# A change to a kernel

A Trainium2 kernel in raw Bass. Each change is traced through the code before it is run; then its result is given, and at the end why.

## The inputs

The reference program's inputs, by name, type and shape:

~~~text
L0_attn_x: float32 [2, 2048, 256]
L0_attn_Wq: float32 [256, 256]
L0_attn_Wk: float32 [256, 256]
L0_attn_Wv: float32 [256, 512]
L0_attn_Wg: float32 [256, 512]
L0_attn_Wgk1: float32 [256, 16]
L0_attn_Wgk2: float32 [16, 256]
L0_attn_bgk2: float32 [256]
L0_attn_Wo: float32 [512, 256]
L0_attn_g_norm_weight: float32 [128]
L0_ffn_Wr: float32 [256, 8]
L0_ffn_W1: float32 [8, 256, 384]
L0_ffn_W2: float32 [8, 384, 256]
L0_ffn_W3: float32 [8, 256, 384]
L1_attn_ln_gamma: float32 [256]
L1_attn_ln_beta: float32 [256]
L1_attn_W_in: float32 [256, 1024]
L1_attn_conv_w: float32 [512, 1, 4]
L1_attn_conv_b: float32 [512]
L1_attn_A_log: float32 [16]
L1_attn_B_mat: float32 [16, 512]
L1_attn_C_mat: float32 [512, 16]
L1_attn_D_vec: float32 [512]
L1_attn_Wd: float32 [512, 512]
L1_attn_bd: float32 [512]
L1_attn_W_out: float32 [512, 256]
L1_ffn_Wq: float32 [2048, 256]
L1_ffn_keys: float32 [8, 128, 2, 128]
L1_ffn_W_in: float32 [512, 256]
L1_ffn_W_out: float32 [256, 512]
L1_ffn_in_a: float32 [4096, 256]
L1_ffn_in_b: float32 [4096, 512]
L1_ffn_out_a: float32 [4096, 512]
L1_ffn_out_b: float32 [4096, 256]
L2_attn_W_ret: float32 [256, 256]
L2_attn_b_ret: float32 [256]
L2_attn_ln1_scale: float32 [256]
L2_attn_ln1_bias: float32 [256]
L2_attn_W1: float32 [256, 1024]
L2_attn_b1: float32 [1024]
L2_attn_W2: float32 [1024, 256]
L2_attn_b2: float32 [256]
L2_attn_ln2_scale: float32 [256]
L2_attn_ln2_bias: float32 [256]
L2_ffn_k0: bool [512, 1024]
L2_ffn_k1: bool [1024, 1024]
L2_ffn_k2: bool [1024, 256]
L2_ffn_s0: float32 []
L2_ffn_s1: float32 []
L2_ffn_s2: float32 []
L3_attn_q_proj_weight: float32 [256, 256]
L3_attn_k_proj_weight: float32 [256, 256]
L3_attn_v_proj_weight: float32 [256, 256]
L3_attn_o_proj_weight: float32 [256, 256]
L3_ffn_theta: float32 [256, 256]
L3_ffn_phi: float32 [256, 256]
L3_ffn_theta_noise: float32 [256, 256]
L3_ffn_phi_noise: float32 [256, 256]
~~~

## The kernel

This version passes the check below. Parts that the changes do not touch are left out, as marked.

~~~python
from contextlib import ExitStack
import concourse.bass as bass
from concourse import mybir
ALU = mybir.AluOpType
ACT = mybir.ActivationFunctionType
F32 = mybir.dt.float32
F32R = mybir.dt.float32r
BF16 = mybir.dt.bfloat16
U32 = mybir.dt.uint32
I32 = mybir.dt.int32
U8 = mybir.dt.uint8
AX = mybir.AxisListType
T = 4096
# ... lines 14 to 19 left out
class Step:
    def __init__(self, sem, by=1):
        self.sem, self.by, self.n, self.at, self.known = sem, by, 0, {}, False
    def tick(self, *key):
        self.n += self.by
        self.at[key] = self.n
        return self.sem, self.by
    def has(self, *key):
        if not self.known or any(isinstance(k, int) and k < 0 for k in key):
            return self.sem, self.at.get(key, 0) if self.known else 0
        return self.sem, self.at[key]
    def now(self):
        return self.sem, self.n
    def total(self):
        return self.sem, max(self.at.values(), default=0)
class Stage:
    def __init__(self, sem, name):
        self.pe, self.dve, self.act, self.pool = (Step(sem(f"{name}_{e}")) for e in ("pe", "dve", "act", "pool"))
# ... lines 38 to 41 left out
        self.tiles, self.slot, self.before, self.empty = tiles, {}, {}, {}
# ... lines 43 to 49 left out
        self.slot[key], self.before[key], self.last[i] = i, self.last[i], key
# ... lines 51 to 57 left out
    def tile(self, *key):
        return self.tiles[self.slot.get(key, 0)]
    def emptied(self, step, *key):
        if (step, key) not in self.empty.setdefault(key, []):
            self.empty[key].append((step, key))
        return step.tick(*key)
class Mute:
    def then_inc(self, *_):
        return self
# ... lines 67 to 75 left out
    def wait_ge(self, sem, value):
        if self.eng is not None and value > self.seen.get(id(sem), 0):
            self.seen[id(sem)] = value
            self.eng.wait_ge(sem, value)
# ... lines 80 to 124 left out
def build(nc, d, out):
    ctx = ExitStack()
    with ctx:
# ... lines 128 to 130 left out
            def sb(name, shape, dt=F32):
                return stack.enter_context(nc.sbuf_tensor(name, shape, dt))
# ... lines 133 to 143 left out
        sb = alloc(ctx)
        PAIR = [ctx.enter_context(nc.psum_tensor(f"ps{i}", [128, 2, 512], F32)) for i in range(4)]
        PS = [PAIR[i // 2][:, i % 2, :] for i in range(8)]
# ... lines 147 to 154 left out
        K = stage("const")
# ... lines 156 to 160 left out
        def both(t, n):
            return t[:, :, n * BW:(n + 1) * BW]
        def sp_start(sp):
            for n in range(0, NB, 2):
                sp.dma_start(both(xT, n), both(d["x"], n)).then_inc(*XIN[n].tick("x"))
        def act_start(act):
            for n in range(1, NB, 2):
                act.dma_start(both(xT, n), both(d["x"], n)).then_inc(*XIN[n].tick("x"))
        def pool_start(pool):
            pool.memset(ident[:, :], 0.0).then_inc(*K.pool.tick("ident0"))
            pool.wait_ge(*K.pool.has("ident0"))
            pool.affine_select(out=ident[:, :], in_=ident[:, :], compare_op=ALU.not_equal, fill=1.0, base=0,
                               pattern=[[-1, 128]], channel_multiplier=1).then_inc(*K.pool.tick("ident"))
# ... lines 174 to 188 left out
        def pe_norm(pe, S, ps, key, src, ready, sq, rs, by_log=False):
# ... lines 190 to 206 left out
            for c in range(4):
                m = chain(pe, p[:, c * 128:(c + 1) * 128], [(rs[:, 4 + c:5 + c].broadcast_to([128, 128]), ident[:, :])])
            m.then_inc(*S.pe.tick(*key, "bc"))
        def dve_norm(dve, S, ps, key, src, xa, xa_free, rs, scale_bias=None, dst=None, dst_free=(), by_log=False):
# ... lines 211 to 213 left out
            dve.tensor_tensor(xa, src, p[:, None, :].broadcast_to([128, 2, BW]), ALU.subtract).then_inc(
# ... lines 215 to 223 left out
            dve.tensor_tensor(xa, xa, p[:, None, :].broadcast_to([128, 2, BW]), ALU.mult).then_inc(
# ... lines 225 to 232 left out
        def act_norm(act, S, ps, key, xa, sq, sq_free, rs, rs_free, keep_var=None, log_set=None):
# ... lines 234 to 250 left out
        def in_turn(gens, beside=None):
            beside = beside or iter(())
            for n in range(NB + 2):
# ... lines 254 to 258 left out
                if n > 1:
                    for _ in gens[n - 2]:
                        pass
                    next(beside, None)
                    next(beside, None)
            for _ in beside:
                pass
        def each_turn(gens):
            for n in range(NB + 2):
# ... lines 268 to 271 left out
                if n > 1:
                    for _ in gens[n - 2]:
                        pass
                yield
        def norm_all(S, ps, sqs, ready, xn):
            def pe_all(pe, beside=None):
                in_turn([pe_norm(pe, S, ps, (n,), both(xT, n), ready(n), sqs[n % 4], rstd[n % 4]) for n in range(NB)],
                        beside)
            def dve_all(dve, beside=None):
                in_turn([dve_norm(dve, S, ps, (n,), both(xT, n), both(xn, n), [], rstd[n % 4]) for n in range(NB)],
                        beside)
            def act_all(act, beside=None):
                in_turn([act_norm(act, S, ps, (n,), both(xn, n), sqs[n % 4], [S.pe.has(n - 4, "var")], rstd[n % 4],
                                  [S.pe.has(n - 4, "bc")]) for n in range(NB)], beside)
            return pe_all, dve_all, act_all
        def layer_end(eng, *names):
            for name in names:
                for step in stages[name].steps():
                    eng.wait_ge(*step.total())
            eng.wait_ge(XT.sem, max([v for k, v in XT.at.items() if k[0] in names], default=0))
        def layer0():
            TILES = 2 * T // 128 + 7
            NC = T // 128
            NXS, NGY = 6, 8
            ph = ExitStack()
            sb = alloc(ph)
            xn = sb("xn0", [128, 2, T])
# ... lines 299 to 309 left out
            S_ = sb("S", [128, 2, 128])
            Ss = sb("Ss", [128, 4, 128])
            U2 = sb("U2", [128, 2, 128])
            exa, exb = ([sb(f"{n_}{i}", [128, BW]) for i in range(2)] for n_ in ("exa", "exb"))
# ... lines 314 to 316 left out
            ebm, ebe, eem = (sb(n_, [128, 2, 4]) for n_ in ("ebm", "ebe", "eem"))
# ... lines 318 to 323 left out
            ioti = sb("ioti", [128, 128], I32)
            pioi = sb("pioi", [128, 1], I32)
            iot = sb("iot", [128, 128])
            pio = sb("pio", [128, 1])
            lg = sb("lg", [128, NC, 8])
            m8 = sb("m8", [128, NC, 8])
            ix = sb("ix", [128, NC, 8], U32)
# ... lines 331 to 333 left out
            inc = sb("inc", [128, 8, NC])
            pos = sb("pos", [128, 8, NC])
            tl, tinc, tb = (sb(n_, [128, 8, 1]) for n_ in ("tl", "tinc", "tb"))
            posf = sb("posf", [128, 2, NC])
            posu = sb("posu", [128, 2, NC], U32)
            fcmp = sb("fcmp", [128, TILES, 8])
# ... lines 340 to 348 stand in the diff
                return moe_[:, at:at + n]
            xs = [part(i * 256, 256) for i in range(NXS)]
            ys = [part((NXS + i) * 256, 256) for i in range(3)]
            xsT = [part((NXS + 3 + i) * 256, 256).rearrange("p (a b) -> p a b", a=2) for i in range(2)]
            sil, hT = ([part((NXS + 5 + k) * 256 + i * 384, 384).rearrange("p (a b) -> p a b", a=3) for i in range(2)] for k in (0, 3))
            ph.close()
            Gy = [[FW[i // 4][:, (2 * (i % 4) + s) * 256:(2 * (i % 4) + s + 1) * 256] for s in range(2)] for i in range(NGY)]
            xtok = [FW[c // 9][:, (c % 9) * 256:(c % 9 + 1) * 256] for c in range(NC)]
            F1 = [f[:, 0:768].rearrange("p (k c) -> p k c", k=2) for f in FW]
# ... lines 358 to 364 stand in the diff
            qh, kh = [QK[:, i, :] for i in range(2)], [QK[:, 2 + i, :] for i in range(2)]
            cv, dv = ([t_[:, :].rearrange("p (c t) -> p c t", c=4) for t_ in ts] for ts in (exa, exb))
            W0, ROWS = load("w0"), load("rows")
            XSL, FWL = [load(f"xs{i}") for i in range(NXS)], [load(f"fw{i}") for i in range(4)]
            YSO, GYL = [load(f"ys{i}") for i in range(3)], [load(f"gy{i}") for i in range(2 * NGY)]
            LN, AT, FF = stage("ln0"), stage("gla"), stage("moe")
            psa, psf = banks(PS[0:4]), banks(PS[4:8])
            sqs = [part(i * 1024, 1024).rearrange("p (a b) -> p a b", a=2) for i in range(4)]
            names = ("ln0", "gla", "moe")
            def x_ln(n):
                return LN.dve.has(n, "bc")
# ... lines 376 to 385 stand in the diff
                        next(gen)
                        yield pace
                for _ in gen:
                    yield paces[-1][1]
            def weave_layer(attn, experts):
                marks = 2 * NC // HOT
                paces = ((NB + 2, NORM), (NC // 2, ROUTE), (1, PLACES), (marks, MARKS), (BEFORE, FIRST), (2 * TILES - 1, TILE), (1, LAST))
                for _ in on_clock((START, in_steps(attn, (1, 1.0))), (0.0, in_steps(experts, *paces))):
                    pass
            def sp(sp):
                for t_, n_ in ((Wr, "Wr"), (W1g, "Wgk1"), (Wq, "Wq"), (Wk, "Wk"), (Wv, "Wv"), (Wg, "Wg"), (Wo, "Wo")):
                    sp.dma_start(t_[:, :, :], d[n_]).then_inc(*W0.tick(n_))
                sp.dma_start(W2g[:, :], d["Wgk2"]).then_inc(*W0.tick("Wgk2"))
                sp.dma_start(vec[:, :], d["vec0"]).then_inc(*W0.tick("vec0"))
                for k in range(4):
                    c, e = 9 * k, min(9 * k + 9, NC)
# ... lines 402 to 410 stand in the diff
            def pe_attn(pe):
                def low(n):
                    p = psa.fill("g16", n)
                    pe.wait_ge(*x_ln(n))
                    pe.wait_all(psa.freed("g16", n))
                    chain(pe, p[0:16, :], [(W1g[:, k, :], blk(xn, k, n)) for k in range(2)]).then_inc(*AT.pe.tick("g16", n))
# ... lines 417 to 434 left out
                def within(n, c):
                    cs = slice(c * 128, (c + 1) * 128)
# ... lines 437 to 445 left out
                    for h in (0, 2, 1, 3):
                        hs = slice(64 * (h % 2), 64 * (h % 2) + 64)
# ... lines 448 to 459 left out
                def outputs(n, c):
                    cs = slice(c * 128, (c + 1) * 128)
# ... lines 462 to 474 left out
                def mean(n, i):
                    p = psa.fill("ms", n, i)
                    pe.wait_ge(*AT.act.has("sq", n, i))
                    pe.wait_all(psa.freed("ms", n, i))
                    pe.matmul(p[:, :], onesm[:, :], rms[i % 2][:, :], start=True, stop=True).then_inc(*AT.pe.tick("ms", n, i))
# ... lines 480 to 486 left out
                pe.wait_ge(*W0.total())
# ... lines 488 to 537 left out
            def pe_route(pe):
                pe.wait_ge(*W0.total())
                for c in range(0, NC, 2):
                    if c % 8 == 0:
# ... lines 542 to 544 left out
                        pe.wait_all(psf.freed("gate", c // 8))
                    p = psf.fill("rows", c)
                    pe.wait_ge(*x_ln(c // 4))
                    pe.wait_all(psf.freed("rows", c))
# ... lines 549 to 559 left out
            def pe_moe(pe):
# ... lines 561 to 566 left out
                pe.wait_all(psf.freed("rank"))
# ... lines 568 to 572 left out
                pe.wait_all(psf.freed("tok"))
# ... lines 574 to 583 left out
                def columns(i):
                    p = psf.fill("xT", i)
                    pe.wait_ge(*XSL[i % NXS].has(i))
                    pe.wait_all(psf.freed("xT", i))
# ... lines 588 to 590 left out
                def up(i):
                    pe.wait_ge(*FF.act.has("xT", i))
                    pe.wait_ge(*FWL[i % 4].has(i))
                    for F_, what in ((F1, "h"), (F3, "g")):
                        p = psf.fill(what, i)
                        pe.wait_all(psf.freed(what, i))
# ... lines 597 to 600 left out
                def down(i):
                    p = psf.fill("y", i)
                    pe.wait_ge(*FF.dve.has("g", i))
                    pe.wait_all(psf.freed("y", i))
# ... lines 605 to 616 left out
                for c in range(0, NC, 2):
                    p = psf.fill("moe", c)
                    pe.wait_all(psf.freed("moe", c))
                    for i in range(2):
                        pe.wait_ge(*FF.dve.has("both", c + i))
# ... lines 622 to 624 left out
                        q.then_inc(*FF.pe.tick("moe", c + i))
# ... lines 626 to 629 left out
            def dve_attn(dve):
# ... lines 631 to 639 left out
                def decays(n, j):
                    dve.wait_ge(*AT.dve.has("gk", n, j))
                    dve.wait_ge(*AT.act.has("ln", n, j))
                    dve.tensor_tensor(exb[j][:, :], exb[j][:, :], exa[j][:, :], ALU.subtract).then_inc(*AT.dve.tick("sub", n, j))
# ... lines 644 to 648 left out
                    dve.tensor_tensor(dv[j], cv[j], cv[j][:, :, 63:64].broadcast_to([128, 4, 128]), ALU.subtract).then_inc(
# ... lines 650 to 671 left out
                def within(n, c):
# ... lines 673 to 678 left out
                    for hh in range(2):
                        dve.tensor_tensor(at[c % 2][:, hh:4:2, :], psa.tile("a", n, c, hh)[:, 0:256].rearrange("p (h t) -> p h t", h=2),
                                          tri01[:, :, :].broadcast_to([128, 2, 128]), ALU.mult).then_inc(
# ... lines 682 to 759 left out
            def dve_route(dve):
                def own():
                    dve.wait_ge(*FF.dve.now())
                for g in range(NC // 8):
                    cs = range(8 * g, 8 * g + 8)
                    for _ in range(4):
                        yield
                    dve.wait_ge(*FF.pe.has("gate", g))
                    dve.tensor_copy(lg[:, 8 * g:8 * g + 8, :].rearrange("p a b -> p (a b)"), psf.tile("gate", g)[:, 0:64]).then_inc(
                        *psf.emptied(FF.dve, "gate", g))
# ... lines 770 to 777 left out
                dve.tensor_tensor(w8[:, 0, :], m8[:, :, 1], m8[:, :, 0], ALU.subtract).then_inc(*FF.dve.tick("w0"))
# ... lines 779 to 781 left out
                for s in range(2):
                    i = dve.tensor_tensor(oh[s][:, :, :], iot[:, 0:8, None].broadcast_to([128, 8, NC]),
                                          ixf[:, s:s + 1, :].broadcast_to([128, 8, NC]), ALU.is_equal)
# ... lines 785 to 793 left out
            def dve_places(dve):
                def own():
                    dve.wait_ge(*FF.dve.now())
                p = psf.tile("rank")
# ... lines 798 to 805 left out
                dve.scalar_tensor_tensor(out=pos[:, :, :], in0=iot[:, None, 0:NC].broadcast_to(wide), scalar=128.0,
                                         in1=inc[:, :, NC - 1:NC].broadcast_to(wide), op0=ALU.mult, op1=ALU.is_lt).then_inc(
# ... lines 808 to 813 left out
                dve.tensor_tensor(tb[:, :, :], tinc[:, :, :], tl[:, :, :], ALU.subtract)
                dve.tensor_tensor(fcmp[:, :, :], tinc[:, :, 0][:, None, :].broadcast_to([128, TILES, 8]),
                                  iot[:, 0:TILES, None].broadcast_to([128, TILES, 8]), ALU.is_le).then_inc(*FF.dve.tick("fcmp"))
                dve.tensor_tensor(pflat, iflat, counts, ALU.subtract).then_inc(*FF.dve.tick("pos0"))
                own()
                dve.tensor_tensor(pflat, pflat, rank, ALU.add).then_inc(*psf.emptied(FF.dve, "rank"))
                own()
                dve.scalar_tensor_tensor(out=pos[:, :, :], in0=tb[:, :, :].broadcast_to(wide), scalar=128.0, in1=pos[:, :, :],
# ... lines 822 to 831 left out
                dve.tensor_copy(posu[:, :, :], posf[:, :, :]).then_inc(*FF.dve.tick("posu"))
                dve.tensor_reduce(fe[:, :], fcmp[:, :, :], AX.X, ALU.add).then_inc(*FF.dve.tick("fe"))
                own()
                dve.tensor_scalar(fe[:, :], fe[:, :], 7.0, 128.0, ALU.min, ALU.mult).then_inc(*FF.dve.tick("fe8"))
                own()
                dve.tensor_scalar(fidx[:, :], fe[:, :], pio[:, 0:1], None, ALU.add).then_inc(*FF.dve.tick("fidx"))
                hi, lo, flat = phi[:, :, 0], plo[:, :, 0], posf[:, :, :].rearrange("p s c -> p (s c)")
                dve.tensor_scalar(hi, flat, 1 / 128, 63.5 / 128, ALU.mult, ALU.subtract).then_inc(*FF.dve.tick("hi0"))
                own()
                dve.tensor_scalar(hi, hi, 12582912.0, None, ALU.add).then_inc(*FF.dve.tick("hi1"))
                own()
                dve.tensor_scalar(hi, hi, 12582912.0, None, ALU.subtract).then_inc(*FF.dve.tick("phi"))
# ... lines 844 to 846 left out
            def dve_moe(dve):
                yield from each_turn([dve_norm(dve, LN, psf, (n,), both(xT, n), both(xn, n), [], rstd[n % 4], by_log=True)
# ... lines 849 to 852 left out
                for b in range(2 * NC // HOT):
                    ms = slice(b * HOT, (b + 1) * HOT)
                    dve.wait_ge(*FF.dve.has("plo"))
                    dve.wait_ge(*FF.pe.has("marks", b - 2))
                    dve.tensor_tensor(hi1[b % 2], iot[:, None, 0:TILES].broadcast_to([128, HOT, TILES]),
                                      phi[:, ms, :].broadcast_to([128, HOT, TILES]), ALU.is_equal).then_inc(*FF.dve.tick("hi", b))
                    dve.tensor_tensor(lo1[b % 2], iot[:, None, :].broadcast_to([128, HOT, 128]),
# ... lines 860 to 866 stand in the diff
                    dve.wait_ge(*FF.pe.has("y", i))
                    dve.tensor_copy(ys[i % 3][:, :], psf.tile("y", i)[:, 0:256]).then_inc(*psf.emptied(FF.dve, "y", i))
                for i in range(TILES):
                    dve.wait_ge(*FF.pe.has("y", i - 2))
                    dve.wait_ge(*FF.act.has("h", i))
                    dve.wait_ge(*FF.pe.has("g", i))
                    dve.tensor_tensor(hT[i % 2][:, :, :].rearrange("p a b -> p (a b)"),
                                      sil[i % 2][:, :, :].rearrange("p a b -> p (a b)"), psf.tile("g", i)[:, 0:384],
                                      ALU.mult).then_inc(*psf.emptied(FF.dve, "g", i), )
# ... lines 876 to 879 left out
                result(TILES - 1)
                yield from delay(AFTER)
                for c in range(0, NC, 2):
                    for i in range(2):
                        G0, G1 = Gy[(c + i) % NGY]
                        dve.wait_ge(*FF.dve.has("wb"))
                        dve.wait_ge(*GYL[2 * ((c + i) % NGY)].has(c + i))
# ... lines 887 to 889 left out
                        dve.wait_ge(*GYL[2 * ((c + i) % NGY) + 1].has(c + i))
                        dve.scalar_tensor_tensor(out=G0[:, :], in0=G1[:, :], scalar=w8[:, 3, c + i:c + i + 1], in1=G0[:, :],
                                                 op0=ALU.mult, op1=ALU.add).then_inc(*FF.dve.tick("both", c + i))
                    dve.wait_ge(*FF.pe.has("moe", c + 1))
                    dve.wait_ge(*x_before(c // 4))
                    ts = slice(c * 128, (c + 2) * 128)
                    dve.tensor_tensor(xT[:, :, ts], xT[:, :, ts], psf.tile("moe", c)[:, :].rearrange("p (m t) -> p m t", m=2),
                                      ALU.add).then_inc(*x_add(psf, c // 4, "moe", c))
                    yield
            def dve(dve):
                dve.memset(onef[:, :], 1.0)
                dve.memset(Ss[:, :, :], 0.0).then_inc(*AT.dve.tick("Ss0"))
                dve.wait_ge(*FF.pool.has("iota"))
# ... lines 903 to 908 stand in the diff
            def ln_exp(act):
                if table.get("now") != LN_EXP:
                    act.preload_act_table_set(LN_EXP)
                table["now"] = LN_EXP
            def act_attn(act):
                def decays(n, j):
                    act.wait_ge(*AT.dve.has("q", n - 1, j))
                    act.wait_ge(*W0.total())
# ... lines 917 to 953 left out
                def roots(n, h):
                    ln_exp(act)
                    for i in (h, h + 1):
                        act.wait_ge(*AT.pe.has("ms", n, i))
                        act.activation(rms[i % 2][:, :], psa.tile("ms", n, i)[:, :], ACT.Ln, bias=epsc[:, 0:1], scale=2.0
                                       ).then_inc(*psa.emptied(AT.act, "ms", n, i))
                    for i in (h, h + 1):
                        act.wait_ge(*AT.act.has("ms", n, i))
# ... lines 962 to 1006 left out
            def act_route(act):
                for c in range(0, NC, 2):
                    act.wait_ge(*FF.pe.has("rows", c))
                    p = psf.tile("rows", c)
                    for i in range(2):
                        a = act.activation(xtok[c + i], p[:, i * 256:(i + 1) * 256], ACT.Copy)
                    a.then_inc(*psf.emptied(FF.act, "rows", c))
# ... lines 1014 to 1017 left out
            def act_moe(act):
                yield from each_turn([act_norm(act, LN, psf, (n,), both(xn, n), sqs[n % 4], [LN.pe.has(n - 4, "var")], rstd[n % 4],
                                               [LN.pe.has(n - 4, "bc")], log_set=ln_exp) for n in range(NB)])
                yield from act_route(act)
                yield from delay(2 * NC // HOT + 1 + BEFORE)
                def columns(i):
                    act.wait_ge(*FF.pe.has("g", i - 2))
                    act.wait_ge(*FF.pe.has("xT", i))
                    act.activation(xsT[i % 2][:, :, :].rearrange("p a b -> p (a b)"), psf.tile("xT", i)[:, 0:256],
                                   ACT.Copy).then_inc(*psf.emptied(FF.act, "xT", i))
                columns(0)
                for i in range(TILES):
                    if i + 1 < TILES:
# ... lines 1031 to 1034 left out
                    act.activation(sil[i % 2][:, :, :].rearrange("p a b -> p (a b)"), psf.tile("h", i)[:, 0:384],
                                   ACT.Silu).then_inc(*psf.emptied(FF.act, "h", i))
                    yield
                    yield
                yield from delay(AFTER)
                for _ in range(0, NC, 2):
# ... lines 1041 to 1045 left out
            def pool_moe(pool):
                def weights(i):
                    pool.wait_ge(*FF.pe.has("y", i - 4))
                    pool.indirect_dma_start(out=FW[i % 4][:, :], out_offset=None, in_=d["F"],
                                            in_offset=bass.IndirectOffsetOnAxis(ap=fidx[:, i:i + 1], axis=0),
                                            bounds_check=1023, oob_is_err=False).then_inc(*FWL[i % 4].tick(i))
                def rows(i):
                    pool.wait_ge(*FF.pe.has("xT", i - NXS))
                    pool.indirect_dma_start(out=xs[i % NXS], out_offset=None, in_=XR,
# ... lines 1055 to 1063 stand in the diff
                for i in range(3):
                    weights(i)
# ... lines 1066 to 1097 stand in the diff
                pool.affine_select(out=tri01[:, :, :], in_=tri01[:, :, :], compare_op=ALU.is_ge, fill=0.0, base=0,
                                   pattern=[[0, 1], [1, 128]], channel_multiplier=-1).then_inc(*FF.pool.tick("tri"))
                pool.memset(tris[:, :], 1.0).then_inc(*FF.pool.tick("tris1"))
                pool.wait_ge(*FF.pool.has("tris1"))
                pool.affine_select(out=tris[:, :], in_=tris[:, :], compare_op=ALU.is_ge, fill=0.0, base=-1,
                                   pattern=[[1, 128]], channel_multiplier=-1).then_inc(*FF.pool.tick("tris"))
                pool.memset(resm[:, :, :], 1.0).then_inc(*FF.pool.tick("resm1"))
                pool.wait_ge(*FF.pool.has("resm1"))
                pool.memset(resm[:, :, 0:1], 0.0).then_inc(*FF.pool.tick("resm"))
                pool.memset(cres[:, :, :], 1.0).then_inc(*FF.pool.tick("cres1"))
# ... lines 1108 to 1117 stand in the diff
            ph = ExitStack()
            sb = alloc(ph)
            xn = sb("xn1", [128, 2, T])
            GA, GB = sb("gathA", [128, 8, 768]), sb("gathB", [128, 8, 768])
            Wi = sb("mWi", [128, 2, 1024])
# ... lines 1123 to 1141 left out
            mi = sb("mi", [128, 16, 8], U32)
            mif = sb("mif", [128, 16])
            idx = [sb(f"idx{i}", [128, 8], U32) for i in range(3)]
# ... lines 1145 to 1162 left out
            GAT = [[load(f"g{half}{h}") for h in range(8)] for half in range(2)]
# ... lines 1164 to 1172 left out
            def sp(sp):
                sp.dma_start(WqK, d["pWq"]).then_inc(*W1K.tick("pWq"))
                sp.dma_start(keys, d["keys"]).then_inc(*W1K.tick("keys"))
                for t_, n_ in ((Wi, "mWi"), (Wd, "mWd"), (Wu, "mWo"), (Bm, "mB"), (cw, "mcw")):
                    sp.dma_start(t_[:, :, :], d[n_]).then_inc(*W1M.tick(n_))
                for t_, n_ in ((Cm, "mC"), (Al, "mA"), (vec, "vec1")):
                    sp.dma_start(t_[:, :], d[n_]).then_inc(*W1M.tick(n_))
                for t_, n_ in ((Pi, "pWi"), (Po, "pWo")):
                    sp.dma_start(t_[:, :, :], d[n_]).then_inc(*W1P.tick(n_))
                layer_end(sp, *names)
            def act_moments(act, n):
                yield from act_norm(act, LN, psm, (n,), both(xn, n), sqs[n % 4], [LN.pe.has(n - 4, "var")], root[n], [],
                                    keep_var=vars_[:, 4 * n:4 * n + 4])
            def pe_keys(pe):
                for _ in range(10):
                    yield
                pe.wait_ge(*W1K.total())
# ... lines 1190 to 1198 left out
            def act_keys(act):
                for _ in range(10):
# ... lines 1201 to 1207 left out
            def no_keys():
                for _ in range(18):
# ... lines 1210 to 1214 left out
            class Slots:
                def __init__(self):
                    self.now = 0
                def to(self, slot):
                    while self.now < slot:
                        self.now += 1
                        yield
            def pe_mamba(pe):
                pe.wait_ge(*W1M.total())
# ... lines 1224 to 1230 left out
                for n in range(NB):
# ... lines 1232 to 1235 left out
                    for c in range(4):
                        m = pe.matmul(p[:, c * 128:(c + 1) * 128], again[:, 4 * n + c:4 * n + c + 1].broadcast_to([128, 128]),
# ... lines 1238 to 1303 left out
            def pe_peer(pe):
                for t in range(2):
                    yield from pe_route(pe, t)
                def first_half(t):
# ... lines 1308 to 1314 left out
                    pe.wait_ge(*W1P.total())
                    pe.wait_all(psk.freed("hid", t))
                    chain(pe, p[:, :], [(xn[:, k, ts], Pi[:, k, :]) for k in range(2)]).then_inc(*PR.pe.tick("hid", t))
                def finish(t):
# ... lines 1319 to 1321 left out
                    for m in range(2):
                        ms = slice(m * 128, (m + 1) * 128)
# ... lines 1324 to 1357 left out
            def dve_mamba(dve):
# ... lines 1359 to 1379 left out
                dve.wait_ge(*W1M.total())
# ... lines 1381 to 1642 left out
            def act(act):
# ... lines 1644 to 1646 left out
                act.wait_ge(*W1M.total())
# ... lines 1648 to 1652 left out
            def gather(pool, half, t, h):
                pool.indirect_dma_start(out=(GA, GB)[half][:, h, :], out_offset=None, in_=d[f"tab{half}"],
                                        in_offset=bass.IndirectOffsetOnAxis(ap=idx[t % 3][:, h:h + 1], axis=0),
                                        bounds_check=4095, oob_is_err=False).then_inc(*GAT[half][h].tick(t))
            def pool(pool):
                pool.wait_ge(*LN.pe.total())
                pool.wait_ge(*SW.pe.total())
# ... lines 1660 to 1670 left out
        def layer2():
# ... lines 1672 to 1686 left out
            both_ = sb("both", [128, BW])
# ... lines 1688 to 1739 left out
            def dve_mean(dve, S, key, src, xa_, free):
                dve.wait_all(free)
                dve.wait_ge(*S.pe.has(*key, "mu"))
                dve.tensor_tensor(xa_, src, psr.tile(*key, "mu")[:, None, :].broadcast_to([128, 2, BW]), ALU.subtract).then_inc(
# ... lines 1744 to 1747 left out
            def dve_scale(dve, S, key, xa_, sq):
                dve.wait_ge(*S.act.has(*key, "rstd"))
                dve.tensor_tensor(xa_, xa_, sq[:, 0:1, :].broadcast_to([128, 2, BW]), ALU.mult).then_inc(*S.dve.tick(*key, "bc"))
# ... lines 1751 to 1774 left out
            def dve_signs0(dve):
                dve.wait_ge(*WK0.total())
                for k in range(2):
                    dve.tensor_tensor(K0[:, k, :], raw0[:, k, :], raw0[:, 2 + k, :], ALU.subtract).then_inc(*SG.dve.tick("K0", k))
            def dve_signs1(dve, ks):
                dve.wait_ge(*WK1.total())
                for k in ks:
                    dve.tensor_scalar(K1[:, k, :], raw[:, k, :], 2.0, -1.0, ALU.mult, ALU.add).then_inc(*SG.dve.tick("K1", k))
            def dve_signs2(dve):
                dve.wait_ge(*WK2.total())
# ... lines 1785 to 1790 left out
            def pe_reten(pe):
                def sig(n):
                    for m in range(2):
                        ms = slice(m * 128, (m + 1) * 128)
                        p = psr.fill("sig", n, m)
                        pe.wait_ge(*W2R.total())
                        pe.wait_ge(*x_ln(n))
                        pe.wait_all(psr.freed("sig", n, m))
                        chain(pe, p[:, :], [(Wr[:, k, ms], xr(k, n)) for k in range(2)]).then_inc(*RT.pe.tick("sig", n, m))
                sig(0)
                for n in range(NB):
# ... lines 1802 to 1806 left out
                    for m in range(9):
                        yield from at.to(AT["f"] + m // 2)
                        if m < 8:
                            ms = slice(m * 128, (m + 1) * 128)
# ... lines 1811 to 1848 left out
            def pe_binary(pe):
                for n in range(NB):
                    for m in range(8):
                        ms = slice(m * 128, (m + 1) * 128)
# ... lines 1853 to 1856 left out
                        chain(pe, p[:, :], [q for k in range(2) for q in pairs(K0[:, k, ms], xa[:, 0, k, :], xa[:, 1, k, :])]).then_inc(
# ... lines 1858 to 1860 left out
                    for m in range(9):
                        if m < 8:
                            ms = slice(m * 128, (m + 1) * 128)
# ... lines 1864 to 1892 left out
            def dve_reten(dve):
# ... lines 1894 to 1911 left out
                dve.tensor_tensor(W1l[:, :, :].rearrange("p a b -> p (a b)"), W1_,
                                  W1h[:, :, :].rearrange("p a b -> p (a b)").bitcast(F32), ALU.subtract).then_inc(*RT.dve.tick("W1"))
                for n in range(NB):
# ... lines 1915 to 1920 left out
                    if n == 0:
                        dve.wait_ge(*RT.act.has("W2"))
                        dve.tensor_tensor(W2l[:, :, :].rearrange("p a b -> p (a b)"), W2_,
                                          W2h[:, :, :].rearrange("p a b -> p (a b)").bitcast(F32), ALU.subtract).then_inc(*RT.dve.tick("W2"))
# ... lines 1925 to 1933 left out
                    def low(k):
                        dve.wait_ge(*RT.dve.has("n1", n, "out", k))
                        dve.wait_ge(*RT.act.has("n1", n, "high", k))
                        dve.tensor_tensor(sql[:, k, :], h_[:, k, :], sqh[:, k, :].bitcast(F32), ALU.subtract).then_inc(
# ... lines 1938 to 1944 left out
                    for m in range(8):
                        yield from at.to(AT["fl"] + m // 2)
                        dve.wait_ge(*RT.act.has("f", n, m))
                        dve.tensor_tensor(fr[m % 2][:, 1, :], bh[:, m % 2, :], fr[m % 2][:, 0, :].bitcast(F32), ALU.subtract).then_inc(
# ... lines 1949 to 1973 left out
                    dve.tensor_tensor(both(xT, n), both(xT, n), h_, ALU.add).then_inc(*x_add(None, n, "reten", n))
# ... lines 1975 to 2026 left out
            def act_reten(act):
# ... lines 2028 to 2034 left out
                act.wait_ge(*W2R.total())
                sig(0)
                act.wait_ge(*W2U.total())
                act.activation(W1h[:, :, :].rearrange("p a b -> p (a b)"), W1_, ACT.Copy).then_inc(*RT.act.tick("W1"))
                act.wait_ge(*W2D.total())
# ... lines 2040 to 2104 left out
            def pool(pool):
                def split_x(n):
                    pool.wait_ge(*BN.dve.has("xa", n))
                    pool.tensor_tensor(xa[:, 1, :, :], xr2(n), xa[:, 0, :, :].bitcast(F32), ALU.subtract).then_inc(
                        *BN.pool.tick("xa", n))
                split_x(0)
                for n in range(NB):
                    for m in range(8):
                        pool.wait_ge(*RT.dve.has("W1"))
                        pool.wait_ge(*BN.act.has("f1", n, m))
                        pool.tensor_tensor(f1[:, 1, m, :], fa[:, m % 3, :], f1[:, 0, m, :].bitcast(F32), ALU.subtract).then_inc(
# ... lines 2116 to 2118 left out
                    for m in range(8):
                        pool.wait_ge(*BN.dve.has("f2", n, m))
                        pool.tensor_tensor(f2[m % 2][:, 1, :], fa[:, (m + 2) % 3, :], f2[m % 2][:, 0, :].bitcast(F32),
                                           ALU.subtract).then_inc(*BN.pool.tick("f2", n, m))
                layer_end(pool, *names)
            return {"pe": pe, "dve": dve, "act": act, "pool": pool, "sp": sp}
        def layer3():
# ... lines 2126 to 2145 left out
            ms = [sb(f"ms{i}", [16, 128], F32R) for i in range(2)]
# ... lines 2147 to 2157 left out
            LN, WT, PH, PP, MN = stage("ln3"), stage("weights"), stage("phase"), stage("prep"), stage("attn")
# ... lines 2159 to 2161 left out
            def sp(sp):
# ... lines 2163 to 2167 left out
                for i, n_ in enumerate(("theta", "theta_noise", "phi", "phi_noise")):
                    sp.dma_start(th4[i][:, :, :], d[n_]).then_inc(*W3T.tick(n_))
                def result(n):
                    sp.wait_ge(*XT.has("attn", 4 * (n // 4) + 3, n % 4, 1))
                    sp.dma_start(both(out, n), both(xT, n)).then_inc(*OUT.tick(n))
# ... lines 2173 to 2185 left out
                def shift(j, n):
                    sp.wait_ge(*PP.dve.has("max", j, n))
                    for pr in range(2):
                        for hh in range(2):
                            row = QS[j % 2][64 * hh + 48:64 * hh + 49, pr, n * BW:(n + 1) * BW].bitcast(F32)
                            sp.dma_start(row.rearrange("o (q p) -> o q p", q=4),
                                         ms[n % 2][8 * pr + 4 * hh:8 * pr + 4 * hh + 4, :].bitcast(F32)).then_inc(
# ... lines 2193 to 2202 left out
                sp.wait_ge(*OUT.total())
# ... lines 2204 to 2246 left out
            def pe_phase(pe):
                for n in range(NB):
                    for m in range(2):
                        ms = slice(m * 128, (m + 1) * 128)
                        for i in range(2):
# ... lines 2252 to 2255 left out
                            chain(pe, p[:, :], [(TR[i][:, k, ms], blk(xn, k, n)) for k in range(2)]).then_inc(
# ... lines 2257 to 2281 left out
            def pe_prep(pe, j, n):
                Q, K = QS[j % 2], KS[j % 2]
# ... lines 2284 to 2308 left out
            def pe_main(pe, j, n, tail, v):
                g = j % 4
                Q, K = QS[j % 2], KS[j % 2]
# ... lines 2312 to 2363 left out
            def pe(pe):
                pe.wait_ge(*W3A.total())
                pe.wait_ge(*W3O.total())
# ... lines 2367 to 2373 left out
            def dve_start(dve):
                dve.memset(WoP[:, :, :], 0.0).then_inc(*WT.dve.tick("WoP0"))
                dve.tensor_copy(selS[:, :, :], ident[:, :].rearrange("p (j c) -> p j c", j=4)[:, :, 16:17].broadcast_to([128, 4, 32]))
                dve.wait_ge(*W3A.total())
                dve.tensor_scalar(WQK[:, :, :, 0:64], WQK[:, :, :, 0:64], 0.25, None, ALU.mult).then_inc(*WT.dve.tick("quarter"))
            def dve_weights(dve):
                for _ in range(6):
                    yield
                dve.wait_ge(*W3T.total())
                for i, (a0, b0, off) in enumerate(((0, 1, 0.25), (2, 3, 0.0))):
# ... lines 2384 to 2395 left out
                    dve.tensor_tensor(t1, t1, kf[:, 0, :, :], ALU.subtract).then_inc(*WT.dve.tick("t2", i))
# ... lines 2397 to 2603 left out
            def pool_main(pool, j):
# ... lines 2605 to 2609 left out
                    pool.tensor_tensor(On[:, :], osb[:, :], inv[:, :], ALU.mult).then_inc(*MN.pool.tick("on", j, n))
                for n in range(NQ):
                    if n:
                        divide(*preceding(j, n))
                    for kt in range(4 * n, 4 * n + 4):
                        off = (kt - 4 * n) * 128
                        for pr in range(2):
                            P_ = Pb[2 * (kt % 2) + pr][:, :, off:off + 128]
                            pool.wait_ge(*MN.act.has("s2", j, n, kt, pr, 1))
                            pool.affine_select(out=P_, in_=P_, compare_op=ALU.is_ge, fill=0.0, base=0, pattern=[[0, 2], [1, 128]],
                                               channel_multiplier=-1).then_inc(*MN.pool.tick("causal", j, n, kt, pr))
# ... lines 2621 to 2624 left out
            def pool(pool):
                pool.memset(past[:, :], 0.0).then_inc(*WT.pool.tick("past0"))
                pool.wait_ge(*WT.pool.has("past0"))
                pool.affine_select(out=past[:, 384:512], in_=past[:, 384:512], compare_op=ALU.is_ge, fill=NEG, base=0,
                                   pattern=[[-1, 128]], channel_multiplier=1).then_inc(*WT.pool.tick("past"))
# ... lines 2630 to 2664 left out
        for ring in rings:
# ... lines 2666 to 2669 left out
        def _(eng):
            pe_program(tensor_engine(nc, eng))
        @block.vector
        def _(eng):
            dve_program(vector_engine(nc, eng))
        @block.scalar
        def _(eng):
            act_program(scalar_engine(nc, eng))
        @block.gpsimd
        def _(eng):
            pool_program(pool_engine(nc, eng))
        @block.sync
        def _(eng):
# ... lines 2683 to 2696 left out
        return c(np.concatenate(cols, axis=1))
# ... lines 2698 to 2753 left out
~~~

## The check

Each version is built for the chip and then run in the instruction-level simulator with its race detector on. The run must end, and the outputs must be finite and agree with the reference within bounds. A version can fail by a data race, a semaphore race, a deadlock, NaN or inf, wrong values, a read of memory that it has not written, or a refusal by the build. The simulator fills memory that was never written with NaN and refuses most reads of bytes that still belong to an earlier tile.

## Change 1, to the kernel above

~~~diff
--- before.py
+++ after.py
@@ -340,9 +340,10 @@
             fe = sb("fe", [128, TILES])
             fidx = sb("fidx", [128, TILES], U32)
             plo, phi = (sb(n_, [128, 2 * NC, 1]) for n_ in ("plo", "phi"))
-            idi = sb("idi", [128, NC], I32)
-            idt = sb("idt", [128, NC, 1])
-            tok = sb("tok", [128, TILES], U32)
+            idi = sb("idi", [128, 2 * NC], I32)
+            idt = sb("idt", [128, 2 * NC, 1])
+            spare = sb("spare", [128, 1])
+            tok, slot = (sb(n_, [128, TILES], U32) for n_ in ("tok", "slot"))
             FW = [sb(f"FW{i}", [128, 2304]) for i in range(4)]
             moe_ = sb("moe", [128, 256 * (NXS + 2 + 3 + 3 + 3)])
             def part(at, n):
@@ -358,7 +359,7 @@
             F3 = [f[:, 768:1536].rearrange("p (k c) -> p k c", k=2) for f in FW]
             F2 = [f[:, 1536:2304].rearrange("p (k c) -> p k c", k=3) for f in FW]
             XR = nc.dram_tensor("x_rows", (T, 256), F32).ap()
-            YS = nc.dram_tensor("ys_sorted", (TILES * 128, 256), F32).ap()
+            YS = nc.dram_tensor("ys_slots", (2 * T + 128, 256), F32).ap()
             HOT = 8
             lo1, hi1 = ([part(at + i * HOT * n, HOT * n).rearrange("p (a b) -> p a b", a=HOT) for i in range(2)]
                         for at, n in ((0, 128), (2 * HOT * 128, TILES)))
@@ -376,10 +377,10 @@
             def delay(n):
                 for _ in range(n):
                     yield
-            BEFORE, AFTER = 12, 20
+            BEFORE, AFTER = 12, 8
             def tokens(c):
                 return xn[:, :, c * 128:(c + 1) * 128]
-            START, NORM, ROUTE, PLACES, MARKS, FIRST, TILE, LAST = 5.2, 1.7, 1.2, 4.0, 1.6, 0.8, 0.63, 1.1
+            START, NORM, ROUTE, PLACES, MARKS, FIRST, TILE, LAST = 5.2, 1.2, 0.8, 4.0, 1.0, 0.8, 0.63, 0.8
             def in_steps(gen, *paces):
                 for n, pace in paces:
                     for _ in range(n):
@@ -402,9 +403,14 @@
                     sp.wait_ge(*FF.act.has("rows", (e - 1) // 2 * 2))
                     sp.dma_start(XR[c * 128:e * 128, :].rearrange("(c p) k -> p c k", p=128),
                                  FW[k][:, 0:(e - c) * 256].rearrange("p (c k) -> p c k", k=256)).then_inc(*ROWS.tick(k))
-                for i in range(TILES):
-                    sp.wait_ge(*FF.dve.has("y", i))
-                    sp.dma_start(YS[i * 128:(i + 1) * 128, :], ys[i % 3][:, :]).then_inc(*YSO[i % 3].tick(i))
+                for y in YSO:
+                    sp.wait_ge(*y.total())
+                for c in range(NC):
+                    sp.wait_ge(*FF.pe.has("moe", c - NGY))
+                    sp.wait_ge(*FF.dve.has("both", c - NGY))
+                    for s in range(2):
+                        at_ = s * T + c * 128
+                        sp.dma_start(Gy[c % NGY][s], YS[at_:at_ + 128, :]).then_inc(*GYL[2 * (c % NGY) + s].tick(c))
                 layer_end(sp, *names)
             def back(n, c, by):
                 return divmod(4 * n + c - by, 4)
@@ -860,7 +866,16 @@
                                       plo[:, ms, :].broadcast_to([128, HOT, 128]), ALU.is_equal).then_inc(*FF.dve.tick("marks", b))
                     yield
                 dve.wait_ge(*FF.pe.has("marks", 2 * NC // HOT - 1))
-                dve.tensor_copy(tok[:, :], psf.tile("tok")[:, 0:TILES]).then_inc(*psf.emptied(FF.dve, "tok"))
+                places = psf.tile("tok")[:, 0:TILES]
+                dve.tensor_scalar(fe[:, :], places, T + 0.5, float(T), ALU.is_gt, ALU.mult).then_inc(*FF.dve.tick("second"))
+                dve.tensor_scalar(fcmp[:, :, 0], places, 0.5, spare[:, 0:1], ALU.is_lt, ALU.mult).then_inc(*FF.dve.tick("none"))
+                dve.wait_ge(*FF.dve.has("second"))
+                dve.scalar_tensor_tensor(out=fe[:, :], in0=places, scalar=-1.0, in1=fe[:, :], op0=ALU.add, op1=ALU.subtract).then_inc(
+                    *FF.dve.tick("token"))
+                dve.wait_ge(*FF.dve.has("token"))
+                dve.tensor_scalar(tok[:, :], fe[:, :], 0.0, None, ALU.max).then_inc(*FF.dve.tick("tok"))
+                dve.scalar_tensor_tensor(out=slot[:, :], in0=places, scalar=-1.0, in1=fcmp[:, :, 0], op0=ALU.add, op1=ALU.add).then_inc(
+                    *psf.emptied(FF.dve, "tok"))
                 yield from delay(BEFORE)
                 def result(i):
                     dve.wait_ge(*YSO[i % 3].has(i - 3))
@@ -903,6 +918,8 @@
                 dve.tensor_copy(iot[:, :], ioti[:, :])
                 dve.tensor_copy(idt[:, :, 0], idi[:, :])
                 dve.tensor_copy(pio[:, :], pioi[:, :]).then_inc(*FF.dve.tick("iot"))
+                dve.wait_ge(*FF.dve.has("iot"))
+                dve.tensor_scalar(spare[:, :], pio[:, :], 2 * T + 1.0, None, ALU.add).then_inc(*FF.dve.tick("spare"))
                 weave_layer(dve_attn(dve), dve_moe(dve))
                 layer_end(dve, *names)
             table = {}
@@ -1055,9 +1072,9 @@
                                             in_offset=bass.IndirectOffsetOnAxis(ap=tok[:, i:i + 1], axis=0),
                                             bounds_check=T - 1, oob_is_err=False).then_inc(*XSL[i % NXS].tick(i))
                 for b in range(2 * NC // HOT):
-                    c = b * HOT % NC
+                    ms = slice(b * HOT, (b + 1) * HOT)
                     pool.wait_ge(*FF.dve.has("hi", b))
-                    pool.tensor_tensor(hi1[b % 2], hi1[b % 2], idt[:, c:c + HOT, :].broadcast_to([128, HOT, TILES]),
+                    pool.tensor_tensor(hi1[b % 2], hi1[b % 2], idt[:, ms, :].broadcast_to([128, HOT, TILES]),
                                        ALU.mult).then_inc(*FF.pool.tick("marks", b))
                 pool.wait_ge(*FF.dve.has("fidx"))
                 pool.wait_ge(*ROWS.total())
@@ -1066,32 +1083,21 @@
                 pool.wait_ge(*FF.dve.has("tok"))
                 for i in range(NXS - 1):
                     rows(i)
+                def scattered(i):
+                    pool.wait_ge(*FF.dve.has("y", i))
+                    pool.wait_ge(*YSO[(i - 1) % 3].has(i - 1))
+                    pool.indirect_dma_start(out=YS, out_offset=bass.IndirectOffsetOnAxis(ap=slot[:, i:i + 1], axis=0),
+                                            in_=ys[i % 3], in_offset=None, bounds_check=2 * T + 127,
+                                            oob_is_err=False).then_inc(*YSO[i % 3].tick(i))
                 for i in range(TILES):
-                    yield
                     if i + NXS - 1 < TILES:
                         rows(i + NXS - 1)
                     if i + 3 < TILES:
                         weights(i + 3)
-                    yield
-                yield from delay(AFTER // 2)
-                for y in YSO:
-                    pool.wait_ge(*y.total())
-                def gathered(c):
-                    pool.wait_ge(*FF.pe.has("moe", c - NGY))
-                    pool.wait_ge(*FF.dve.has("both", c - NGY))
-                    for s in range(2):
-                        pool.indirect_dma_start(out=Gy[c % NGY][s], out_offset=None, in_=YS,
-                                                in_offset=bass.IndirectOffsetOnAxis(ap=posu[:, s, c:c + 1], axis=0),
-                                                bounds_check=TILES * 128 - 1, oob_is_err=False).then_inc(
-                            *GYL[2 * (c % NGY) + s].tick(c))
-                for c in range(NGY - 2):
-                    gathered(c)
-                yield from delay(AFTER - AFTER // 2)
-                for c in range(0, NC, 2):
-                    for i in range(2):
-                        if c + i + NGY - 2 < NC:
-                            gathered(c + i + NGY - 2)
-                    yield
+                    if i > 1:
+                        scattered(i - 2)
+                for i in range(TILES - 2, TILES):
+                    scattered(i)
             def pool(pool):
                 pool.memset(tri01[:, :, :], 1.0).then_inc(*FF.pool.tick("tri1"))
                 pool.wait_ge(*FF.pool.has("tri1"))
@@ -1108,10 +1114,9 @@
                 pool.wait_ge(*FF.pool.has("cres1"))
                 pool.memset(cres[:, :, 0:1], 0.0).then_inc(*FF.pool.tick("cres"))
                 pool.iota(ioti[:, :], pattern=[[1, 128]], base=0, channel_multiplier=0)
-                pool.iota(idi[:, :], pattern=[[128, NC]], base=0, channel_multiplier=1)
+                pool.iota(idi[:, :], pattern=[[128, 2 * NC]], base=1, channel_multiplier=1)
                 pool.iota(pioi[:, :], pattern=[[0, 1]], base=0, channel_multiplier=1).then_inc(*FF.pool.tick("iota"))
-                for _ in pool_moe(pool):
-                    pass
+                pool_moe(pool)
                 layer_end(pool, *names)
             return {"pe": pe, "dve": dve, "act": act, "pool": pool, "sp": sp}
         def layer1():
~~~

### Trace

1. The diff, hunk by hunk.
- `idi`, `idt` grow to `2 * NC` columns. `spare` [128,1] and `slot` [128,TILES] are new.
- `YS` becomes (2T+128, 256) rows.
- `AFTER` goes 20 to 8; four paces change.
- `sp` drops the linear stores of `ys` and gains the loads into `Gy`, ticking `GYL`.
- `dve_moe` replaces one PSUM copy by five operations on `fe`, `fcmp`, `tok`, `slot`.
- `dve` computes `spare`.
- Pool's marks multiply uses `idt[:, ms, :]`.
- `pool_moe` loses its yields, gains `scattered`, loses `gathered`.
- The iota has base 1 and 64 columns; `pool_moe(pool)` is a plain call.

2. Sizes. T=4096, so NC=32 and TILES=71. `idi` and `idt` each add 128 bytes per partition, `slot` 284, `spare` 4. Growth is under 1 KiB and the total cannot be formed from the printed lines.

3. Identifiers. Flat index m = s*32+c, from `posf` [128,2,NC] viewed as "p (s c)". The iota gives 1+128m+p = 1+4096s+128c+p. At m=0, p=0 it is 1; at m=32, p=0 it is 4097; at m=63, p=127 it is 8192. `b` runs 0..7, and `ms` is 0:8 up to 56:64, the same slice as `phi[:, ms, :]`. The copy into `idt[:, :, 0]` has 64 columns on both sides. Could 13-bit values lose bits in the marks matmul? `lo1` and `hi1` are F32 views of `moe_`; the matmul lines are left out, and no printed line makes them a narrower type.

4. Decoding. An empty place holds 0.
- places=1: `second` 0, token 0, slot 0.
- places=4096: 4096 > 4096.5 is false, token 4095, slot 4095.
- places=4097: `second` 4096, token 0, slot 4096.
- places=8192: token 4095, slot 8191.
- places=0: token is -1, raised to 0 by `ALU.max`. `none` = 1 * spare, and `spare` = p+8193, so slot = -1+8193+p = 8192+p, at most 8319.

`bounds_check=2 * T + 127` is 8319 and `YS` has 8320 rows. Empty places of one tile go to distinct rows, so no index repeats within one DMA.

5. Operands. Each new Vector instruction reads one tensor from PSUM (`places`) and at most one from SBUF, which meets the PSUM page's limit of one PSUM tensor input. `none` mixes an immediate 0.5 with the pointer scalar `spare`; the scalar operand page describes an fp32 immediate beside another scalar of any dtype. Output shapes are all [128,71].

6. Same-engine hazards on the Vector engine. Is `spare` finished before `none` reads it? The "spare" tick is early on `FF.dve`, and the later wait on "plo" is for a higher value of that counter. That wait also covers the `fidx` read of `fe` and the reduce over `fcmp`. With "second" = v, "none" = v+1, "token" = v+2: the token operation waits v before reading `fe`. `tok` and `slot` follow the wait for v+2, which includes the write of `fcmp[:, :, 0]`. All are ordered.

7. Does Pool see `slot` written? Pool waits `FF.dve.has("tok")`. `tok` ticks that key at v+3. Then `psf.emptied(FF.dve, "tok")` executes `step.tick(*key)`, which sets `at[("tok",)]` again, to v+4. So `has("tok")` yields v+4, the completion of `slot`. The same value guards reuse of the PSUM bank, and it comes after all four reads of `places`. The overwritten key closes this question.

8. Pool as a plain function. Every line of `pool_moe` is printed between context and diff. All `yield` lines are removed, so the body executes at the call. No yield survives to make it a generator.

9. Scatter order. i=0: waits y(0), then `YSO[2].has(-1)`, a negative key giving 0. i=1: `YSO[0].has(0)`=16. i=35: `YSO[34 % 3 = 1].has(34)`. i=70: `YSO[0].has(69)`. The loop issues 0..68, the tail issues 69 and 70. Two tiles can both write spare rows 8192+p, but each scatter waits for the full completion of the one before. The DMA page of the Trainium skill requires that completion wait, since queue order alone does not order two writes. One semaphore never has two transfers in flight.

10. `ys` reuse. `result(i)` waits `YSO[i % 3].has(i - 3)` before overwriting. Can this cycle with Pool? Scatter i-3 is issued in Pool iteration i-1, after `rows(i+4)` (needs xT(i-2)) and `weights(i+2)` (needs y(i-2)). y(i-2) needs `g` of i-2, which precedes result(i) on the Vector engine. Its bank needs an older fill emptied. For i=3: scatter 0 needs y(1) on PE, which needs no result 3. At the tail, iteration 68 issues no `rows` or `weights`. No cycle appears.

11. SP loads. SP waits all three `YSO` totals, so all 71 scatters have landed. The 8192 real rows cover every assignment. Load c, s reads rows s*4096+128c .. +128: c=0 gives 0 and 4096, c=31 gives 3968 and 8064, ending at 8192. `Gy` lies in FW[0..1]; scatter 70 implies y(70) on PE, hence every weight read is done. For c=8, SP waits "moe" 0 and "both" 0 before refilling Gy[0]; these follow the reads of G0 and G1. `GYL` is now ticked only by SP, with earlier loads consumed before reuse. The Vector engine's waits on both halves remain.

12. Paces and `AFTER`. Do the engines stay in the same order? PE, Vector and Scalar programs take the same shared constants, so the merge moves alike on the three. With the new numbers the moe additions begin near clock 142, formerly 174. If they now pass an attention addition to the same x block, the result depends on `x_before` and `x_add`, whose definitions are left out. Their arguments name the block, and the Vector engine waits before adding; nothing printed shows a fixed predecessor.

13. End of layer. The `tok` and `slot` offset reads and the `ys` reads finish before SP passes the `YSO` totals. "both" and "moe" depend on those loads, and `layer_end` waits their stage totals.

14. Weighing. The riskiest new access is the scatter's read of `slot` behind a wait named "tok", closed by `return step.tick(*key)` in `emptied`. Next is the overlapping spare rows, closed by the wait on `YSO[(i - 1) % 3]`. What remains is the unseen `x_before` under the new paces. The forecast is that the version passes.

Verdict before the run: it passes the check (chance of passing: 82 in 100).

### Result

The version passed the check. It also gave the right result on a Trainium2 chip.

## Why change 1 passed

A near version failed with a data race:

~~~text
RaceCondition: Single-core race (core 0)
WRITE(ys_slots) without proper synchronization with prior op WRITE(ys_slots) that updates ys1_in to 368, but this WRITE only waited on ys1_in >= 352. Both are SDMA packets (numbered per (queue, engine) ring, over the whole run, in the order their producers registered them): prior is packet #209 on SWDGE queue 0 (qPoolDynamic) engine 8; current is packet #210 on SWDGE queue 0 (qPoolDynamic) engine 8: same ring (engine 8), but no packet from #209 up to (not including) #210 carries DMB or WB, and a bit on the later packet itself orders nothing before it. Remedy: DMB or WB on the earlier packet (o [cut]
[cut]
~~~

From that version to this one:

~~~diff
--- before.py
+++ after.py
@@ -1086,4 +1086,5 @@
                 def scattered(i):
                     pool.wait_ge(*FF.dve.has("y", i))
+                    pool.wait_ge(*YSO[(i - 1) % 3].has(i - 1))
                     pool.indirect_dma_start(out=YS, out_offset=bass.IndirectOffsetOnAxis(ap=slot[:, i:i + 1], axis=0),
                                             in_=ys[i % 3], in_offset=None, bounds_check=2 * T + 127,
~~~

The new scatter sends every empty place of a tile to row 8192+p: `slot` is `places` - 1 + `spare`, with `places` 0 and `spare` p+8193. Two tiles that both have an empty place on partition p therefore write the same row of `YS`. The real places decode to rows 0 to 8191, one each, so only the 128 spare rows can collide.

The line that orders them is `pool.wait_ge(*YSO[(i - 1) % 3].has(i - 1))`. Each scatter is issued only after the previous one's full increment.

The near version lacks exactly that line. Its message has a prior write that takes `ys1_in` to 368 = 23·16. That is the 23rd tick of `YSO[1]`, scatter 67. The later write had waited only for 352, scatter 64. That value likely reached Pool through "y", because `result(67)` waits `YSO[i % 3].has(i - 3)`. The later write is likely scatter 68; the message does not number it. No `rows` or `weights` call falls between those two scatters.

The rule is in the message and in the DMA page: a shared ring does not order two writes, and the completion semaphore does. `slot` itself is safe because `psf.emptied(FF.dve, "tok")` ticks the key "tok" again, so Pool's wait covers it.

The trace in hindsight. The forecast was right. Step 9 decided it, together with step 4: shared spare rows, and a wait on the preceding scatter. The near run fails on that ordering. Recounted and correct: 8192+p up to 8319 against 8320 rows, ticks v to v+4, last scatter 70 waiting for 69, and clocks 142.4 against 174.5.

Step 5 is false in two details that do not change the verdict: the instructions that write `tok` and `spare` read only SBUF, not `places`, and `spare` is [128,1], not [128,71]. The limit of one PSUM tensor input holds all the same. Step 3 rested on left-out matmul lines for the exactness of identifiers up to 8192, and step 12 on the left-out `x_before` and `x_add`. The passing simulator run settles both doubts for the check, and the right result on the chip agrees for the run made there.

To carry over. When linear stores become indirect scatters that send padding to shared spare rows, check that each scatter waits for the full completion of any earlier one that can write the same row. A wait that only protects reuse of the source buffer, here three tiles back, leaves neighbouring scatters unordered.
